# A change to a kernel

A Trainium2 kernel in Tile for eight cores. Each change is traced through the code before it is run; then its result is given, and at the end why.

## The inputs

From the reference program:

~~~python
kernel_name = 'mk_perceiver_d1_seqx_r2_171e0f'
~~~

The reference program's inputs, by name, type and shape, before any split over the cores:

~~~text
x: bfloat16 [16, 64, 512]
ctx_1024: bfloat16 [16, 1601, 512]
L0_xattn_Wq: bfloat16 [512, 512]
L0_xattn_Wk: bfloat16 [512, 512]
L0_xattn_Wv: bfloat16 [512, 512]
L0_xattn_Wp: bfloat16 [512, 512]
L0_xattn_bp: bfloat16 [512]
L0_attn_Wq: bfloat16 [512, 512]
L0_attn_bq: bfloat16 [512]
L0_attn_Wk: bfloat16 [512, 512]
L0_attn_bk: bfloat16 [512]
L0_attn_Wv: bfloat16 [512, 512]
L0_attn_bv: bfloat16 [512]
L0_attn_Wo: bfloat16 [512, 512]
L0_attn_bo: bfloat16 [512]
L0_ffn_W_fc: bfloat16 [2048, 512]
L0_ffn_W_proj: bfloat16 [512, 2048]
~~~

## The kernel

This version passes the check below.

~~~python
from fractions import Fraction
import ml_dtypes
import numpy as np
import concourse.bass as bass
from concourse import mybir
from concourse.kernels.custom_comms.operand import DstId, remote_transfer
from concourse.libnrt import CoreAddress, get_dma_mask_from_physical, logical_to_physical_core_id
from concourse.masks import make_identity
B3 = ("core_a", "core_b", "hbm")
BF = mybir.dt.bfloat16
F32 = mybir.dt.float32
AF = mybir.ActivationFunctionType
OP = mybir.AluOpType
NH, HD, D, NQ, NK, NB = 16, 32, 512, 64, 1601, 2
FF = 2048
EPS = 1e-5
SC = HD ** -0.5
def input_shard_spec():
    return {"x": (B3, None, None), "ctx_1024": (B3, None, None)}
def lif_thresholds(beta=Fraction(9, 10), thr=Fraction(1), steps=5):
    pieces = [(None, None, Fraction(0), Fraction(0), 0)]
    for _ in range(steps):
        new = []
        for lo, hi, a, c, n in pieces:
            cuts = [lo]
            if a > 0:
                t = (thr - c) / a
                if (lo is None or t > lo) and (hi is None or t < hi):
                    cuts.append(t)
            cuts.append(hi)
            for l, h in zip(cuts, cuts[1:]):
                fired = (a > 0 and l is not None and a * l + c >= thr) or (a == 0 and c > thr)
                a2, c2 = beta * a + 1, beta * c - (thr if fired else 0)
                t = (thr - c2) / a2
                if (l is None or t > l) and (h is None or t < h):
                    new.append((l, t, a2, c2, n))
                    new.append((t, h, a2, c2, n + 1))
                else:
                    new.append((l, h, a2, c2, n + (l is not None and a2 * l + c2 >= thr)))
        pieces = new
    out = []
    for (_, h, _, _, n), (l, _, _, _, m) in zip(pieces, pieces[1:]):
        assert h == l and m >= n
        out += [float(h)] * (m - n)
    assert len(out) == steps and pieces[0][4] == 0
    return out
def tables():
    bf = ml_dtypes.bfloat16
    bias = -(2.0 ** np.linspace(-4.0, -0.3, NH))[:, None] * np.arange(NQ)[None, :]
    E = np.repeat(np.exp(bias).reshape(2, 2, 4, NQ).transpose(1, 3, 0, 2).reshape(128, 8)[:, :, None], HD, axis=2).astype(bf)
    ind = np.zeros((4, 128), bf)
    ali = np.zeros((4, 4, 2, NQ), bf)
    for half in range(2):
        a = np.stack([np.stack([bias[4 * (2 * gh + half) + r] for gh in range(2)]) for r in range(4)]) / SC
        hi = a.astype(bf)
        ali[half], ali[2 + half] = hi, (a - hi.astype(np.float64)).astype(bf)
        ind[half, half * 64:half * 64 + 64] = ind[2 + half, half * 64:half * 64 + 64] = 1
    sel = np.zeros((128, 2, NQ), bf)
    for r in range(4):
        for gh in range(2):
            sel[32 * r + gh, gh, :] = 1
    return {"E": E, "ind": ind, "ali": ali, "sel": sel}
def kernel(tc, ins, outs):
    nc = tc.nc
    PS = bass.MemoryType.PSUM
    x, ctx = ins["x"], ins["ctx_1024"]
    cf = ctx.rearrange("b s d -> (b s) d")
    xf = x.rearrange("b s d -> (b s) d")
    taus = lif_thresholds()
    consts = tables()
    with (
        tc.tile_pool(name="w", bufs=1) as wp,
        tc.tile_pool(name="work", bufs=1) as wk,
        tc.tile_pool(name="pt", bufs=3) as ptp,
        tc.tile_pool(name="pm", bufs=3, space=PS) as pm,
        tc.tile_pool(name="pa", bufs=1, space=PS) as pa,
    ):
        nc.scalar.preload_act_table_set("natural_log_exp_and_others")
        def wload(name, shape=(128, 4, 512)):
            return wp.tile(list(shape), BF, name=name)
        yT = wload("yT", (128, 4, NB * NK + 14))
        ytail = wload("ytail", (128, 4, 16))
        x_all = wload("x_all", (128, 512))
        x_row = wload("x_row", (64, 2, 512))
        Wk, Wv, Wq, Wp = (wload(n) for n in ("Wk", "Wv", "Wq", "Wp"))
        aq, ak, av, ao = (wload(n) for n in ("aqT", "akT", "avT", "aoT"))
        fc = wload("fcT", (128, 4, FF))
        pj = wload("pjT", (128, 16, 512))
        bpr, bor = wload("bpr", (64, 512)), wload("bor", (64, 512))
        bq, bk, bv = (wload(n, (128, 4)) for n in ("bq", "bk", "bv"))
        E, ind, ali, sel = (wload(n, c.shape) for n, c in consts.items())
        def natural(w):
            return w.rearrange("(k p) e -> p k e", p=128)
        def tr(out, in_):
            nc.sync.dma_start_transpose(out=out, in_=in_)
        def ytr(a, b):
            tr(yT[:, :, a:b], cf[a:b, :])
        wk_in = natural(ins["L0_xattn_Wk"])
        nc.scalar.dma_start(out=Wk[:, :, 0:256], in_=wk_in[:, :, 0:256])
        ytr(0, 256)
        nc.scalar.dma_start(out=Wk[:, :, 256:512], in_=wk_in[:, :, 256:512])
        ytr(256, 512)
        nc.scalar.dma_start(out=x_all[:], in_=xf)
        nc.scalar.dma_start(out=Wv[:], in_=natural(ins["L0_xattn_Wv"]))
        ytr(512, 1024)
        nc.scalar.dma_start(out=Wq[:], in_=natural(ins["L0_xattn_Wq"]))
        for a, b in ((1024, 1616), (1616, 2128), (2128, 2640), (2640, 3200)):
            ytr(a, b)
        tr(ytail[:], cf[3186:3202, :])
        nc.gpsimd.tensor_copy(yT[:, :, 3200:3202], ytail[:, :, 14:16])
        nc.sync.dma_start(out=Wp[:], in_=natural(ins["L0_xattn_Wp"]))
        nc.sync.dma_start(out=x_row[:], in_=x.rearrange("b s d -> s b d"))
        nc.sync.dma_start(out=bpr[:], in_=ins["L0_xattn_bp"][:].partition_broadcast(64))
        nc.sync.dma_start(out=bor[:], in_=ins["L0_attn_bo"][:].partition_broadcast(64))
        for t, (n, c) in zip((E, ind, ali, sel), consts.items()):
            nc.sync.dma_start(out=t[:], in_=nc.inline_tensor(c, name="tbl_" + n)[:])
        with nc.allow_non_contiguous_dma(reason="small bias columns"):
            for t, n in ((bq, "bq"), (bk, "bk"), (bv, "bv")):
                nc.sync.dma_start(out=t[:], in_=ins["L0_attn_" + n].rearrange("(k p) -> p k", p=128))
        for t, n in ((aq, "Wq"), (ak, "Wk"), (av, "Wv"), (ao, "Wo")):
            tr(t[:], ins["L0_attn_" + n][:, :])
        for i in range(4):
            tr(fc[:, :, i * 512:(i + 1) * 512], ins["L0_ffn_W_fc"][i * 512:(i + 1) * 512, :])
        for i in range(4):
            tr(pj[:, i * 4:(i + 1) * 4, :], ins["L0_ffn_W_proj"][:, i * 512:(i + 1) * 512])
        ident = wload("ident", (128, 128))
        make_identity(nc, ident[:])
        ones = wload("ones", (128, 32))
        nc.gpsimd.memset(ones[:], 1.0)
        epsc = wp.tile([128, 1], F32, name="epsc")
        nc.gpsimd.memset(epsc[:], EPS)
        negm = wload("negm", (128, 4, 32))
        nc.gpsimd.memset(negm[:], 0.0)
        def mm(shape, dtype=F32, tag="mm"):
            return pm.tile(list(shape), dtype, tag=tag, name=tag)
        turn = [""]
        def wtile(shape, dtype, tag):
            tag = tag + turn[0]
            return wk.tile(list(shape), dtype, tag=tag, name=tag)
        def ln_apply_T(X, mv, n, tag, then=lambda: None):
            rs = wtile([n, 2], F32, "rs")
            nc.scalar.activation(rs[:, 0:1], mv[:, 1:2], AF.Ln, bias=epsc[:n, :])
            nc.scalar.activation(rs[:, 1:2], rs[:, 0:1], AF.Exp, scale=-0.5)
            xn = wtile([n, 512], BF, "xn" + tag)
            for c in range(2):
                nc.vector.tensor_scalar(xn[:, c * 256:(c + 1) * 256], X[c], mv[:, 0:1], rs[:, 1:2], OP.subtract, OP.mult)
            then()
            yield
            tp = mm([128, 4, n], BF)
            for k in range(4):
                nc.tensor.transpose(tp[:, k, :], xn[:, k * 128:(k + 1) * 128], ident[:n, :n])
            xT = wtile([128, 4, n], BF, "xT" + tag)
            nc.vector.tensor_copy(xT[:], tp[:])
            return xT
        def recip(out, in_, tag):
            l = wtile([128, 256], F32, tag)
            nc.scalar.activation(l[:], in_, AF.Ln)
            nc.scalar.activation(out, l[:], AF.Exp, scale=-1.0)
        KT = wload("KT", (128, 4, NK))
        V = wload("V", (128, 13, 512))
        QT = wload("QT", (128, 4, 128))
        res = wload("res", (128, 2, 256))
        def kproj(b, c):
            k0 = b * NK + c * 512
            k1 = min(k0 + 512, (b + 1) * NK)
            parts = [(k0, k1)] if b or c else [(0, 256), (256, 512)]
            for g2 in ((0, 1), (2, 3)):
                for a, e in parts:
                    for g in g2:
                        p = mm([128, 512])
                        for k in range(4):
                            nc.tensor.matmul(p[:, :e - a], lhsT=Wk[:, k, g * 128:(g + 1) * 128], rhs=yT[:, k, a:e], start=k == 0, stop=k == 3)
                        (nc.scalar.copy if g == 3 else nc.vector.tensor_copy)(KT[:, g, a - b * NK:e - b * NK], p[:, :e - a])
                        yield
        def vproj(b, t):
            k0 = b * NK + t * 128
            n = min(128, (b + 1) * NK - k0)
            p = mm([128, 512])
            for k in range(4):
                nc.tensor.matmul(p[:n, :], lhsT=yT[:, k, k0:k0 + n], rhs=Wv[:, k, :], start=k == 0, stop=k == 3)
            (nc.scalar.copy if t % 2 else nc.vector.tensor_copy)(V[:n, t, :], p[:n, :])
        def scores(b, ts):
            sc = pa.tile([128, 4, 512], F32, tag="sc", name="sc")
            for i, t in enumerate(ts):
                k0 = t * 128
                n = min(128, NK - k0)
                for g in range(4):
                    for r in range(4):
                        nc.tensor.matmul(sc[:n, r, i * 256 + g * 64:i * 256 + g * 64 + 64], lhsT=KT[r * 32:(r + 1) * 32, g, k0:k0 + n],
                                         rhs=QT[r * 32:(r + 1) * 32, g, b * 64:(b + 1) * 64], start=True, stop=True, tile_position=(r * 32, 0))
            n = min(128, NK - ts[0] * 128)
            pt = ptp.tile([128, 4, 512], BF, tag="pt", name="pt")
            w = 256 * len(ts)
            nc.scalar.activation(pt[:n, :, :w], sc[:n, :, :w], AF.Exp, scale=SC)
            if len(ts) == 1:
                return pt, pt
            ps = ptp.tile([128, 4, 256], BF, tag="ps", name="ps")
            nc.vector.tensor_add(ps[:], pt[:, :, 0:256], pt[:, :, 256:512])
            return pt, ps
        def pv(b, ts, pts, acc):
            pt, ps = pts
            for i, t in enumerate(ts):
                n = min(128, NK - t * 128)
                last = t == 12
                for g in range(4):
                    for r in range(4):
                        h = 4 * g + r
                        nc.tensor.matmul(acc[r * 32:(r + 1) * 32, g * 64:(g + 1) * 64], lhsT=V[:n, t, h * 32:(h + 1) * 32],
                                         rhs=pt[:n, r, i * 256 + g * 64:i * 256 + (g + 1) * 64], start=t == 0 and g == 0, stop=last,
                                         tile_position=(0, r * 32), skip_group_check=True)
            for r in range(4):
                nc.tensor.matmul(acc[r * 32:(r + 1) * 32, 256:512], lhsT=ones[:n, :], rhs=ps[:n, r, 0:256],
                                 start=False, stop=last, tile_position=(0, r * 32), skip_group_check=True)
        accs, fill = {}, []
        def xattn(b):
            pend = None
            for c in range(7):
                ts = [2 * c, 2 * c + 1] if c < 6 else [12]
                if b == 0 and c < 2:
                    yield from kproj(0, c)
                elif c % 2 == 0 and (b or c > 2):
                    yield from kproj(b, c // 2)
                if b == 0 and c == 0:
                    pro = prologue()
                    for t in range(4):
                        next(pro, None)
                        vproj(b, t)
                elif b or c > 1:
                    for t in ts:
                        vproj(b, t)
                        yield
                pt = scores(b, ts)
                if pend:
                    if b not in accs:
                        accs[b] = pa.tile([128, 512], F32, tag="acc", name="acc")
                    pv(b, *pend, accs[b])
                yield c == 6 or None
                pend = (ts, pt)
            pv(b, *pend, accs[b])
            yield
        bo2 = wp.tile([64, 512], F32, name="bo2")
        bvr = wload("bvr", (128, 4, 64))
        def prologue():
            st = wtile([128, 6], F32, "st")
            nc.vector.bn_stats(st[:], x_all[:])
            mv = wtile([128, 2], F32, "mv")
            nc.vector.bn_aggr(mv[:], st[:])
            xT = yield from ln_apply_T([x_all[:, 0:256], x_all[:, 256:512]], mv, 128, "a")
            yield
            p = mm([128, 4, 128])
            for g in range(4):
                for k in range(4):
                    nc.tensor.matmul(p[:, g, :], lhsT=Wq[:, k, g * 128:(g + 1) * 128], rhs=xT[:, k, :], start=k == 0, stop=k == 3)
            nc.vector.tensor_copy(QT[:], p[:])
            yield
        def side():
            nc.gpsimd.tensor_copy(bvr[:], bv[:].unsqueeze(2).to_broadcast([128, 4, 64]))
            p = mm([64, 512])
            for k in range(4):
                nc.tensor.matmul(p[:], lhsT=bvr[:, k, :], rhs=ao[:, k, :], start=k == 0, stop=k == 3)
            nc.vector.tensor_add(bo2[:], p[:], bor[:])
        def two_banks(n, w):
            t = pa.tile([128, 4, 512], F32, tag="sc", name="sc")
            return [t[:n, i, 0:w] for i in range(2)]
        def out_proj(aT, W, add, split, banks=None):
            w = 512 // split
            X = banks or [mm([64, w])[:] for _ in range(split)]
            st = wtile([64, split, 6], F32, "st2")
            for c in range(split):
                for i, a in enumerate(add):
                    nc.tensor.matmul(X[c], lhsT=ident[:64, :64], rhs=a[:, c * w:(c + 1) * w], start=i == 0, stop=False)
            yield
            for c in range(split):
                for g in range(4):
                    nc.tensor.matmul(X[c], lhsT=aT[:, g, :], rhs=W[:, g, c * w:(c + 1) * w], start=False, stop=g == 3)
                nc.vector.bn_stats(st[:, c, :], X[c])
            mv = wtile([64, 2], F32, "mv2")
            nc.vector.bn_aggr(mv[:], st[:].rearrange("p a b -> p (a b)"))
            return [X[c * split // 2][:, c * 256 % w:c * 256 % w + 256] for c in range(2)] + X, mv
        def v4(ap):
            return ap.rearrange("p (g q) -> p g q", g=4)
        def tail(b):
            acc = accs[b]
            aT = wtile([128, 4, 64], BF, "aT")
            rec = wtile([128, 256], F32, "rec")
            recip(rec[:], acc[:, 256:512], "lns")
            nc.vector.tensor_tensor(aT[:], v4(acc[:, 0:256]), v4(rec[:]), OP.mult)
            x1, mv = yield from out_proj(aT, Wp, [x_row[:, b, :], bpr[:]], 1)
            x1s = wtile([64, 512], F32, "x1s")
            x1h, x1l = (wtile([64, 512], BF, n) for n in ("x1h", "x1l"))
            n1 = yield from ln_apply_T(x1, mv, 64, "b", lambda: nc.scalar.copy(x1s[:], x1[2]))
            nc.gpsimd.tensor_add(x1s[:], x1s[:], bo2[:])
            nc.gpsimd.tensor_copy(x1h[:], x1s[:])
            nc.gpsimd.tensor_sub(x1l[:], x1s[:], x1h[:])
            yield
            qk = []
            for w, bias, nm in ((aq, bq, "q2"), (ak, bk, "k2")):
                p = mm([128, 4, 64])
                for g in range(4):
                    for k in range(4):
                        nc.tensor.matmul(p[:, g, :], lhsT=w[:, k, g * 128:(g + 1) * 128], rhs=n1[:, k, :], start=k == 0, stop=k == 3)
                t = wtile([128, 4, 64], BF, nm)
                nc.vector.tensor_tensor(t[:], p[:], bias[:].unsqueeze(2).to_broadcast([128, 4, 64]), OP.add)
                qk.append(t)
            yield
            sq = pa.tile([128, 4, 512], F32, tag="sc", name="sc")
            for r in range(4):
                nc.tensor.matmul(sq[:, r, 0:128], lhsT=ind[:], rhs=ali[:, r, :, :], start=True, stop=False, skip_group_check=True)
            for g in range(4):
                for r in range(4):
                    h0 = (g % 2) * 64
                    nc.tensor.matmul(sq[h0:h0 + 64, r, (g // 2) * 64:(g // 2) * 64 + 64], lhsT=qk[0][r * 32:(r + 1) * 32, g, :], rhs=qk[1][r * 32:(r + 1) * 32, g, :],
                                     start=False, stop=True, tile_position=(r * 32, h0), skip_group_check=True)
            nc.vector.tensor_reduce(negm[:, :, 0:2], sq[:, :, 0:128].rearrange("p r (c k) -> p r c k", c=2), mybir.AxisListType.X, OP.max, negate=True)
            p = mm([128, 256])
            for k in range(4):
                for b2 in range(2):
                    nc.tensor.matmul(p[b2 * 64:(b2 + 1) * 64, :], lhsT=n1[:, k, :], rhs=av[:, k, :].rearrange("p (a b e) -> p b a e", a=2, b=2)[:, b2],
                                     start=k == 0, stop=k == 3, tile_position=(0, b2 * 64), skip_group_check=True)
            v2 = wtile([128, 8, HD], BF, "v2")
            nc.vector.tensor_tensor(v2[:], p[:].rearrange("p (h d) -> p h d", h=8), E[:], OP.mult)
            yield
            mp = mm([128, 128], BF)
            nc.tensor.transpose(mp[:], negm[:].rearrange("p r c -> p (r c)"), ident[:])
            mT = wtile([128, 128], BF, "mT")
            nc.vector.tensor_copy(mT[:], mp[:])
            sc = pa.tile([128, 4, 512], F32, tag="sc", name="sc")
            hs = [(a, b2, r) for a in range(2) for b2 in range(2) for r in range(4)]
            for a, b2, r in hs:
                nc.tensor.matmul(sc[b2 * 64:(b2 + 1) * 64, r, a * 64:(a + 1) * 64], lhsT=qk[1][r * 32:(r + 1) * 32, 2 * a + b2, :], rhs=qk[0][r * 32:(r + 1) * 32, 2 * a + b2, :],
                                 start=a == 0, stop=False, tile_position=(r * 32, b2 * 64), skip_group_check=True)
            for a, b2, r in hs:
                nc.tensor.matmul(sc[b2 * 64:(b2 + 1) * 64, r, a * 64:(a + 1) * 64], lhsT=sel[r * 32:(r + 1) * 32, a, :], rhs=mT[r * 32:(r + 1) * 32, b2 * 64:(b2 + 1) * 64],
                                 start=False, stop=True, tile_position=(r * 32, b2 * 64), skip_group_check=True)
            p2 = wtile([128, 4, 128], BF, "p2")
            nc.scalar.activation(p2[:], sc[:, :, 0:128], AF.Exp, scale=SC)
            yield
            o = pa.tile([128, 4, 512], F32, tag="sc", name="sc")
            for bank, lhs in ((2, E), (0, v2)):
                for a, b2, r in hs:
                    nc.tensor.matmul(o[r * 32:(r + 1) * 32, bank + b2, a * 64:(a + 1) * 64], lhsT=lhs[b2 * 64:(b2 + 1) * 64, a * 4 + r, :], rhs=p2[b2 * 64:(b2 + 1) * 64, r, a * 64:(a + 1) * 64],
                                     start=True, stop=True, tile_position=(b2 * 64, r * 32), skip_group_check=True)
            oT = wtile([128, 4, 64], BF, "oT")
            rec = wtile([128, 2, 128], F32, "rec2")
            ln2 = wtile([128, 2, 128], F32, "ln2")
            nc.scalar.activation(ln2[:], o[:, 2:4, 0:128], AF.Ln)
            nc.scalar.activation(rec[:], ln2[:], AF.Exp, scale=-1.0)
            nc.vector.tensor_tensor(oT[:].rearrange("p (a b) q -> p b a q", a=2), o[:, 0:2, 0:128].rearrange("p b (a q) -> p b a q", a=2),
                                    rec[:].rearrange("p b (a q) -> p b a q", a=2), OP.mult)
            x2, mv = yield from out_proj(oT, ao, [x1h[:], x1l[:]], b + 1)
            x5 = wtile([128, 256], F32, "x5")
            n2 = yield from ln_apply_T(x2, mv, 64, "c", lambda: [nc.scalar.mul(x5[c * 64:(c + 1) * 64, :], x2[c], 5.0) for c in range(2)])
            yield
            hT = wtile([128, 16, 64], BF, "hT")
            ys = []
            def ffn1(f4):
                p = mm([128, 4, 64])
                for f in range(4):
                    ff = f4 * 4 + f
                    for k in range(4):
                        nc.tensor.matmul(p[:, f, :], lhsT=fc[:, k, ff * 128:(ff + 1) * 128], rhs=n2[:, k, :], start=k == 0, stop=k == 3)
                rl = wtile([128, 4, 64], F32, "rl")
                nc.scalar.activation(rl[:], p[:], AF.Relu)
                nc.vector.tensor_tensor(hT[:, f4 * 4:(f4 + 1) * 4, :], rl[:], p[:], OP.mult)
            def ffn2(f4):
                if f4 == 0:
                    if b == 0:
                        y0 = mm([128, 256])
                    ys.extend([y0[:, c * 128:(c + 1) * 128] for c in range(2)] if b == 0 else two_banks(128, 128))
                for c, y in enumerate(ys):
                    for f in range(f4 * 4, f4 * 4 + 4):
                        for hf in range(2):
                            c0 = hf * 256 + c * 128
                            nc.tensor.matmul(y[hf * 64:(hf + 1) * 64, :], lhsT=hT[:, f, :], rhs=pj[:, f, c0:c0 + 128], start=f == 0 and (b or c) == b, stop=f == 15,
                                             tile_position=(0, hf * 64), skip_group_check=True)
            for stage, f4 in ((ffn1, 0), (ffn1, 1), (ffn1, 2), (ffn2, 0), (ffn1, 3), (ffn2, 1), (ffn2, 2)):
                stage(f4)
                yield
            ffn2(3)
            for tau in taus:
                for c, y in enumerate(ys):
                    xs = x5[:, c * 128:(c + 1) * 128]
                    nc.vector.scalar_tensor_tensor(xs, y, tau, xs, OP.is_gt, OP.add)
            for c in range(2):
                nc.vector.tensor_scalar(res[:, b, c * 128:(c + 1) * 128], x5[:, c * 128:(c + 1) * 128], 0.2, None, OP.mult)
            yield
        warm = wload("warm", (128, 512))
        nc.vector.memset(warm[:], 0.0)
        every = wload("every", (128, 8, 512))
        nc.gpsimd.memset(every[:], 0.0)
        of = outs[0].rearrange("(r b) s (h c) -> h s r b c", b=2, h=2)
        def send(cc, b):
            slot = cc.sems[b]
            cs = slice(b * 256, (b + 1) * 256)
            for arm in tc.SwitchCoreId([mybir.EngineType.Pool], n=128):
                rank = arm.logical % 8
                phys = [logical_to_physical_core_id(arm.logical - rank + r, arm.node_id_4) for r in range(8)]
                if rank == 0:
                    nc.gpsimd.tensor_copy(every[:, 0, cs], res[:, b, :])
                    if b == 0:
                        cc.wait_entry_barrier(synchronizes=[every[:, 1:8, :]])
                    n = sum(get_dma_mask_from_physical(p, phys[0]).bit_count() for p in phys[1:])
                    cc.wait_inc(slot, n, acquire=[every[:, 1:8, cs]])
                else:
                    to = CoreAddress.from_physical(phys[0])
                    cc.remote_dma_fused([remote_transfer(
                        dst_ids=[DstId(rid=to.rid, pnc=to.pnc)], dma_engine_mask=get_dma_mask_from_physical(phys[rank], phys[0]),
                        remote_sem=slot.sem, src=res[:, b, :], dst=every[:, rank, cs])])
        def store(b):
            for h in range(2):
                nc.sync.dma_start(out=of[h, :, :, b, :], in_=every[h * 64:(h + 1) * 64, :, b * 256:(b + 1) * 256])
        PE = {mybir.EngineType.PE}
        with tc.manual_schedule(engines=PE):
            pw = mm([128, 512])
            for _ in range(8):
                nc.tensor.matmul(pw[:], lhsT=warm[:, 0:128], rhs=warm[:], start=True, stop=True)
            u0, u1 = xattn(0), xattn(1)
            for mark in u0:
                if mark:
                    break
            next(u1)
            next(u0)
            side()
            t0, t1 = tail(0), tail(1)
            def step(t, k):
                turn[0] = k
                more = next(t, False) is None
                turn[0] = ""
                return more
            for i, mark in enumerate(u1, 1):
                for _ in range([1, 4, 9, 10, 11, 13, 22, 24, 28].count(i)):
                    step(t0, "0")
                if mark:
                    break
            i = 0
            for k in ['0', 'e', '1', '0', '1', 'f', '0', '0', '0', '0', 'd3', '1', 'd4', '1', '0', '1', 'd2', '1', '0', 'd3', '1', 'd8', '1', 'd18', '1', 'd4', '1', '1', '1', '1']:
                if k in "01":
                    step((t0, t1)[int(k)], k)
                elif k == "e":
                    next(u1)
                elif k == "f":
                    fill.append(pa.tile([128, 512], F32, tag="acc", name="acc"))
                    nc.tensor.matmul(fill[0][:, 256:512], lhsT=warm[:, 0:128], rhs=warm[:, 0:256], start=True, stop=True, skip_group_check=True)
                else:
                    for _ in range(int(k[1:])):
                        nc.tensor.matmul(fill[0][:, 256:512], lhsT=warm[:, 0:128], rhs=warm[:, 0:256], start=False, stop=True, skip_group_check=True)
            while step(t0, "0"):
                pass
        with tc.collective(replica_groups=[list(range(8))], shared_outs=[every[:, 1:8, :]], sems=2) as cc:
            send(cc, 0)
            with tc.manual_schedule(engines=PE):
                while step(t1, "1"):
                    pass
            send(cc, 1)
        store(0)
        store(1)
~~~

## The check

Each version is built for the chip and then run in the instruction-level simulator with its race detector on. The run must end, and the outputs must be finite and agree with the reference within bounds. A version can fail by a data race, a semaphore race, a deadlock, NaN or inf, wrong values, a read of memory that it has not written, or a refusal by the build. The simulator fills memory that was never written with NaN and refuses most reads of bytes that still belong to an earlier tile. Tile gives a tile its slot at its first write; tiles of one tag take their slots in the order in which the code first writes them, while other ready work may be reordered; a deadlock over slots is found when the kernel is built.

## Change 1, to the kernel above

~~~diff
--- before.py
+++ after.py
@@ -15,6 +15,7 @@
 FF = 2048
 EPS = 1e-5
 SC = HD ** -0.5
+SUM_RANGE = 1e13
 def input_shard_spec():
     return {"x": (B3, None, None), "ctx_1024": (B3, None, None)}
 def lif_thresholds(beta=Fraction(9, 10), thr=Fraction(1), steps=5):
@@ -142,6 +143,7 @@
             nc.scalar.activation(rs[:, 0:1], mv[:, 1:2], AF.Ln, bias=epsc[:n, :])
             nc.scalar.activation(rs[:, 1:2], rs[:, 0:1], AF.Exp, scale=-0.5)
             xn = wtile([n, 512], BF, "xn" + tag)
+            live[tag] = xn
             for c in range(2):
                 nc.vector.tensor_scalar(xn[:, c * 256:(c + 1) * 256], X[c], mv[:, 0:1], rs[:, 1:2], OP.subtract, OP.mult)
             then()
@@ -179,7 +181,7 @@
             for k in range(4):
                 nc.tensor.matmul(p[:n, :], lhsT=yT[:, k, k0:k0 + n], rhs=Wv[:, k, :], start=k == 0, stop=k == 3)
             (nc.scalar.copy if t % 2 else nc.vector.tensor_copy)(V[:n, t, :], p[:n, :])
-        def scores(b, ts):
+        def scores(b, ts, shift=None):
             sc = pa.tile([128, 4, 512], F32, tag="sc", name="sc")
             for i, t in enumerate(ts):
                 k0 = t * 128
@@ -187,7 +189,10 @@
                 for g in range(4):
                     for r in range(4):
                         nc.tensor.matmul(sc[:n, r, i * 256 + g * 64:i * 256 + g * 64 + 64], lhsT=KT[r * 32:(r + 1) * 32, g, k0:k0 + n],
-                                         rhs=QT[r * 32:(r + 1) * 32, g, b * 64:(b + 1) * 64], start=True, stop=True, tile_position=(r * 32, 0))
+                                         rhs=QT[r * 32:(r + 1) * 32, g, b * 64:(b + 1) * 64], start=True, stop=shift is None, tile_position=(r * 32, 0))
+                        if shift:
+                            nc.tensor.matmul(sc[:n, r, i * 256 + g * 64:i * 256 + g * 64 + 64], lhsT=shift[0][r * 32:(r + 1) * 32, g, :n],
+                                             rhs=shift[1][r * 32:(r + 1) * 32, :], start=False, stop=True, tile_position=(r * 32, 0))
             n = min(128, NK - ts[0] * 128)
             pt = ptp.tile([128, 4, 512], BF, tag="pt", name="pt")
             w = 256 * len(ts)
@@ -211,7 +216,10 @@
             for r in range(4):
                 nc.tensor.matmul(acc[r * 32:(r + 1) * 32, 256:512], lhsT=ones[:n, :], rhs=ps[:n, r, 0:256],
                                  start=False, stop=last, tile_position=(0, r * 32), skip_group_check=True)
-        accs, fill = {}, []
+        accs, fill, live = {}, [], {}
+        bad = wp.tile([128, 1], BF, name="bad")
+        nc.gpsimd.memset(bad[:], 0.0)
+        flag = wp.tile([1, 1], mybir.dt.int32, name="flag")
         def xattn(b):
             pend = None
             for c in range(7):
@@ -238,6 +246,31 @@
                 pend = (ts, pt)
             pv(b, *pend, accs[b])
             yield
+        def xattn_max(b):
+            nm = wtile([64, 4, 32], BF, "nm")
+            nc.vector.memset(nm[:], 0.0)
+            part = wtile([64, 4], F32, "part")
+            for g in range(4):
+                for r in range(4):
+                    for j in range(4):
+                        w = min(512, NK - j * 512)
+                        p = mm([64, 512])
+                        nc.tensor.matmul(p[:, :w], lhsT=QT[r * 32:(r + 1) * 32, g, b * 64:(b + 1) * 64], rhs=KT[r * 32:(r + 1) * 32, g, j * 512:j * 512 + w],
+                                         start=True, stop=True, tile_position=(r * 32, 0))
+                        nc.vector.tensor_reduce(part[:, j:j + 1], p[:, :w], mybir.AxisListType.X, OP.max)
+                    nc.vector.tensor_reduce(nm[:, r, g:g + 1], part[:], mybir.AxisListType.X, OP.max, negate=True)
+            mp = mm([128, 64], BF)
+            nc.tensor.transpose(mp[:], nm[:].rearrange("q r c -> q (r c)"), ident[:64, :64])
+            mT = wtile([128, 64], BF, "nmT")
+            nc.vector.tensor_copy(mT[:], mp[:])
+            rows = wtile([128, 4], F32, "rows")
+            nc.vector.tensor_reduce(rows[:], ident[:].rearrange("p (r c) -> p c r", r=4)[:, 0:4, :], mybir.AxisListType.X, OP.add)
+            pick = wtile([128, 4, 128], BF, "pick")
+            nc.vector.tensor_copy(pick[:], rows[:].unsqueeze(2).to_broadcast([128, 4, 128]))
+            accs[b] = pa.tile([128, 512], F32, tag="acc", name="acc")
+            for c in range(7):
+                ts = [2 * c, 2 * c + 1] if c < 6 else [12]
+                pv(b, ts, scores(b, ts, (pick, mT)), accs[b])
         bo2 = wp.tile([64, 512], F32, name="bo2")
         bvr = wload("bvr", (128, 4, 64))
         def prologue():
@@ -279,12 +312,18 @@
             return [X[c * split // 2][:, c * 256 % w:c * 256 % w + 256] for c in range(2)] + X, mv
         def v4(ap):
             return ap.rearrange("p (g q) -> p g q", g=4)
-        def tail(b):
+        def tail(b, redo=False):
             acc = accs[b]
             aT = wtile([128, 4, 64], BF, "aT")
             rec = wtile([128, 256], F32, "rec")
             recip(rec[:], acc[:, 256:512], "lns")
             nc.vector.tensor_tensor(aT[:], v4(acc[:, 0:256]), v4(rec[:]), OP.mult)
+            if not redo:
+                ext = wtile([128, 2], F32, "ext")
+                nc.vector.tensor_reduce(ext[:, 0:1], acc[:, 256:512], mybir.AxisListType.X, OP.max)
+                nc.vector.tensor_reduce(ext[:, 1:2], acc[:, 256:512], mybir.AxisListType.X, OP.min)
+                nc.vector.scalar_tensor_tensor(bad[:], ext[:, 0:1], SUM_RANGE, bad[:], OP.is_gt, OP.add)
+                nc.vector.scalar_tensor_tensor(bad[:], ext[:, 1:2], 1.0 / SUM_RANGE, bad[:], OP.is_lt, OP.add)
             x1, mv = yield from out_proj(aT, Wp, [x_row[:, b, :], bpr[:]], 1)
             x1s = wtile([64, 512], F32, "x1s")
             x1h, x1l = (wtile([64, 512], BF, n) for n in ("x1h", "x1l"))
@@ -293,6 +332,10 @@
             nc.gpsimd.tensor_copy(x1h[:], x1s[:])
             nc.gpsimd.tensor_sub(x1l[:], x1s[:], x1h[:])
             yield
+            if b and not redo:
+                nbad = mm([1, 1])
+                nc.tensor.matmul(nbad[:], lhsT=bad[:], rhs=ones[:, 0:1], start=True, stop=True)
+                nc.vector.tensor_copy(flag[:], nbad[:])
             qk = []
             for w, bias, nm in ((aq, bq, "q2"), (ak, bk, "k2")):
                 p = mm([128, 4, 64])
@@ -349,6 +392,7 @@
                                     rec[:].rearrange("p b (a q) -> p b a q", a=2), OP.mult)
             x2, mv = yield from out_proj(oT, ao, [x1h[:], x1l[:]], b + 1)
             x5 = wtile([128, 256], F32, "x5")
+            live["x5"] = x5
             n2 = yield from ln_apply_T(x2, mv, 64, "c", lambda: [nc.scalar.mul(x5[c * 64:(c + 1) * 64, :], x2[c], 5.0) for c in range(2)])
             yield
             hT = wtile([128, 16, 64], BF, "hT")
@@ -432,23 +476,47 @@
                     step(t0, "0")
                 if mark:
                     break
-            i = 0
-            for k in ['0', 'e', '1', '0', '1', 'f', '0', '0', '0', '0', 'd3', '1', 'd4', '1', '0', '1', 'd2', '1', '0', 'd3', '1', 'd8', '1', 'd18', '1', 'd4', '1', '1', '1', '1']:
-                if k in "01":
-                    step((t0, t1)[int(k)], k)
-                elif k == "e":
-                    next(u1)
-                elif k == "f":
-                    fill.append(pa.tile([128, 512], F32, tag="acc", name="acc"))
-                    nc.tensor.matmul(fill[0][:, 256:512], lhsT=warm[:, 0:128], rhs=warm[:, 0:256], start=True, stop=True, skip_group_check=True)
+            def play(seq):
+                for k in seq:
+                    if k in "01":
+                        step((t0, t1)[int(k)], k)
+                    elif k == "e":
+                        next(u1)
+                    elif k == "f":
+                        fill.append(pa.tile([128, 512], F32, tag="acc", name="acc"))
+                        warmup(1)
+                    else:
+                        warmup(int(k[1:]))
+            def warmup(n):
+                for i in range(n):
+                    nc.tensor.matmul(fill[-1][:, 256:512], lhsT=warm[:, 0:128], rhs=warm[:, 0:256], start=True, stop=True, skip_group_check=True)
+            play(['0', 'e', '1', '0', '1', 'f', '0', '0', '0', '0', 'd3', '1', 'd4', '1', '0', '1', 'd2', '1', '0', 'd3', '1', 'd8', '1'])
+        unsafe = nc.values_load(flag[0:1, 0:1], min_val=0, max_val=512)
+        xn1, x51 = live["c"], live["x5"]
+        with tc.If(unsafe > 0):
+            turn[0] = "0"
+            for b in (1, 0):
+                if b == 0:
+                    for c in range(4):
+                        for _ in kproj(0, c):
+                            pass
+                    for t in range(13):
+                        vproj(0, t)
+                xattn_max(b)
+                t = tail(b, True)
+                if b:
+                    for _ in range(8):
+                        next(t)
+                    nc.vector.tensor_copy(xn1[:], live["c"][:])
+                    nc.vector.tensor_copy(x51[:], live["x5"][:])
                 else:
-                    for _ in range(int(k[1:])):
-                        nc.tensor.matmul(fill[0][:, 256:512], lhsT=warm[:, 0:128], rhs=warm[:, 0:256], start=False, stop=True, skip_group_check=True)
-            while step(t0, "0"):
-                pass
+                    for _ in t:
+                        pass
+            turn[0] = ""
         with tc.collective(replica_groups=[list(range(8))], shared_outs=[every[:, 1:8, :]], sems=2) as cc:
             send(cc, 0)
             with tc.manual_schedule(engines=PE):
+                play(['f', 'd18', '1', 'd4', '1', '1', '1', '1'])
                 while step(t1, "1"):
                     pass
             send(cc, 1)
~~~

### Trace

1. Diff in order.
 - `SUM_RANGE = 1e13`: a constant.
 - `live[tag] = xn`: a Python record of the xn tile.
 - `scores(b, ts, shift=None)`: optional second matmul per (g, r) into `sc`, operands `shift[0]` and `shift[1]`.
 - `live`, `bad` [128,1] BF, `flag` [1,1] int32, in pool `w`.
 - `xattn_max`: tags `nm`, `part`, `nmT`, `rows`, `pick`, plus `mm`, `acc`, `sc`.
 - `tail(b, redo)`: `ext` [128,2], updates of `bad`; for b=1 a `nbad` tile of tag `mm` and the write of `flag`; `live["x5"]`.
 - Schedule: the list is split into two `play` calls, `while step(t0, "0")` is removed, `values_load` and `tc.If` come between, the fill matmuls become `start=True`.

2. Does t0 still finish without its drain loop? Yields of `tail`: 1 out_proj, 2 ln "b", 3 after x1l, 4 qk, 5 v2, 6 p2, 7 out_proj, 8 ln "c", 9 after n2, 10 to 16 the seven ffn stages, 17 after the write of `res`. For u1, c=0 gives 4+2+1=7 yields, c=1 gives 3, and so on to 30 after c=5; c=6 gives 4+1, then the mark at 36. One `next(u1)` came earlier, so i runs to 35 and all nine counts up to 28 fire. The first `play` holds eight '0' entries: 9+8=17. Yield 17 lies after the `res[:, 0, ...]` writes, so `send(cc, 0)` reads finished bytes.

3. Where does t1 stand at the If? The first `play` holds eight '1' entries: two before 'f', then after d3, d4, '0', d2, d3, d8. It is paused at yield 8, in ln "c", with xn and x5 written and the transposes still to come. The redo's `for _ in range(8): next(t)` reaches the same point, since the skipped `if not redo` parts contain no yield. After resuming, t1 reads only xn, x5, `ident`, weights and tiles still to be allocated; the redo replaces exactly xn1 and x51.

4. Does `live["c"]` name t1's tile when captured? t0 passes ln "c" at its step 8, at i=24 of the u1 loop; t1 passes at the last '1'. The last writer is t1, for `live["x5"]` too. In the redo turn is "0", so the tags are `xnc0` and `x50`, distinct from `xnc1` and `x51`. The copy sources do not alias their targets.

5. `acc` has one slot. accs[0]'s readers, now including the two `ext` reductions, sit in t0's step 1 at i=1. accs[1]'s first write is the pv of c=1, several `next(u1)` later. accs[1] is read in t1's step 1, which precedes 'f'. fill[0]'s last write is d8, before the If. Inside the If accs[1] is new, read by tail(1), then accs[0] is new, read by tail(0). The second `play` opens with 'f', taking a fresh tile, and `fill[-1]` selects it. Had fill[0] been used after the If, the slot would cycle; the new 'f' closes that.

6. `mm` has three slots. At t1's step 4, t0's y0 is held (steps 13 to 17). x1 was released after step 2 and tp after step 3, so nbad, q2 and k2 share two slots, each evacuated by VectorE at once. t1's pair of X tiles comes at step 7, after t0's step 17 has read y0 for the last time. No cycle forms. In `xattn_max` each p is reduced before the slot returns.

7. `bad`: memset by GpSimd, then four `scalar_tensor_tensor` updates, all traced before the nbad matmul (t0 step 1, t1 step 1, then t1 step 4). ext[:, 0:1] and ext[:, 1:2] are each written just before being read. The sum over 128 partitions is at most 4×128=512, equal to `max_val=512`. Operands are bf16 [128,1] against ones[:, 0:1], output [1,1] fp32 in PSUM; VectorE converts it to int32 in SBUF. The accumulator `bad` is an elementwise output holding small integers exact in bf16. `values_load` reads `flag` after that write, and Tile orders it.

8. Legality in the redo. `rows` is an fp32 sum of ident viewed [128,4,4], giving 1 where p%32==c. `pick` spreads it to [128,4,128]. `nm` [64,4,32] is zeroed, its columns 0 to 3 filled with −max; transposed it gives mp [128,64], row 32r+g. The shift matmul contracts 32 rows at row group r and adds −max of head (g, r). The last w is 1601−1536=65.

9. Does the added matmul in `scores` break accumulation? The first has `start=True, stop=False`, and the very next adds to the same columns of bank r before another start touches that bank. The Trainium skill's PSUM page says a `first_mm` clears bits over the whole bank and quadrants, not data, so finished columns survive. Different row tiles r write different banks of `sc`. Without shift, `stop=shift is None` is True as before.

10. KT and V in the redo: b=1 runs first, while they hold batch 1; for b=0 they are rebuilt from yT, which nothing overwrites. `kproj(0, c)` for c=0 to 3 and 13 `vproj` calls cover all 1601 keys. tail(0, True) runs to its end and rewrites res[:, 0].

11. Fill matmuls with `start=True`: they overwrite columns 256 to 511 of a tile that nobody reads; warm is zero and written. The second set stands in the inner manual schedule, on PE alone.

12. Space: added tiles are about 1.5 KiB per partition (pick 1024, nm 256, nmT 128, small ones). The sum is near 200,000 bytes against about 212,992 usable. PSUM stays 3+4+1=8 banks.

13. Values: with sums inside 1e−13 to 1e13 the branch is skipped and the main path's arithmetic is unchanged; if taken, the shifted softmax is mathematically equal. The lowering of `values_load` and the If is not printed; nothing visible conflicts with it.

14. No fault was found. The riskiest access is the read of `res[:, 0]` after the drain loop's removal, closed by the 9+8=17 steps; next is the `acc` slot across the If, closed by the new 'f'. The forecast is a pass, the remaining doubt lying in how the conditional block is built.

Verdict before the run: it passes the check (chance of passing: 77 in 100).

### Result

The version passed the check.

## Why change 1 passed

A near version deadlocked:

~~~text
concourse.bass_interp.DeadlockException: Deadlock detected!
Tile acc_2430 (needed by I-2210, BassTileConditionalBlock from kernel.py::496) is waiting for a slot of tag 'acc' (without tag= or offset=, a tile's tag is its name) of pool 'pa' (bufs=1); all of that tag's slots are held by acc_1866.
If the tiles on a line above must be live at the same time, raise bufs= for their tag or give some of them another tag.
Core 0, ins I-4809, BassTileSwitchBlock from kernel.py::439 deadlocked waiting for instruction I-4804, InstTensorScalarPtr from kernel.py::429 to complete in instruction I-4809
[cut]
~~~

From that version to this one:

~~~diff
--- before.py
+++ after.py
@@ -490,5 +490,5 @@
             def warmup(n):
                 for i in range(n):
-                    nc.tensor.matmul(fill[0][:, 256:512], lhsT=warm[:, 0:128], rhs=warm[:, 0:256], start=True, stop=True, skip_group_check=True)
+                    nc.tensor.matmul(fill[-1][:, 256:512], lhsT=warm[:, 0:128], rhs=warm[:, 0:256], start=True, stop=True, skip_group_check=True)
             play(['0', 'e', '1', '0', '1', 'f', '0', '0', '0', '0', 'd3', '1', 'd4', '1', '0', '1', 'd2', '1', '0', 'd3', '1', 'd8', '1'])
         unsafe = nc.values_load(flag[0:1, 0:1], min_val=0, max_val=512)
@@ -517,5 +517,5 @@
             send(cc, 0)
             with tc.manual_schedule(engines=PE):
-                play(['d18', '1', 'd4', '1', '1', '1', '1'])
+                play(['f', 'd18', '1', 'd4', '1', '1', '1', '1'])
                 while step(t1, "1"):
                     pass
~~~

The `acc` tag has one slot (`bufs=1`), and the easiest break is across `with tc.If(unsafe > 0):`. The block's `xattn_max` allocates `accs[b] = pa.tile([128, 512], F32, tag="acc", name="acc")`, so the slot must be free before the block can start.

The tile made by the first 'f' is then the holder. Its last access is the 'd8' batch inside the first `play`, ahead of the block. After the block, `play(['f', 'd18', '1', 'd4', '1', '1', '1', '1'])` takes a fresh tile, and `fill[-1]` writes that one. Both lines are needed.

The near version shows what they prevent. There the second list had no 'f' and `warmup` wrote `fill[0]`, so 'd18' and 'd4' kept the old tile live past the block. The message says acc_2430, needed by I-2210, a conditional block, waits for the tag's slot held by acc_1866. By the code, acc_1866 is the first fill tile: the other earlier `acc` tiles, `accs[0]` and `accs[1]`, are last read in the first steps of `t0` and `t1`, before 'f'. The block waits for the slot, and the tile's last matmuls come after the block. The waiting SwitchBlock, I-4809, is likely downstream: a send waiting for a `tensor_scalar`.

The rule, from the message and the code: a one-slot tile used on both sides of a conditional that allocates the same tag can never be released in time when the later use has to come after the block, as 'd4' does here behind the step of `t1`.

On a chip. No chip run of this version is shown, and a pass in the simulator leaves that open.

The trace in hindsight. The forecast was right. Step 5 decided it: it foresaw that `fill[0]` used after the If would cycle the slot, and closed that with the new 'f' and `fill[-1]`. Recounted and holding: 9+8=17 steps for t0, t1 paused at its eighth yield, 36 yields of u1 up to the mark, 3+4+1=8 banks, and the bound 4×128=512.

Step 14 put the `res[:, 0]` read ahead of the `acc` slot; the near run shows the slot was the live danger. Step 13 left the lowering of `values_load` and the If as an open doubt; the pass settles that it builds and simulates. Whether the check's inputs entered the redo branch is not shown, so its values remain not run as far as the result tells.

To carry over. When a conditional block that allocates from a one-slot tag is placed in the middle of a schedule, check that every earlier tile of that tag has its last access before the block, and that later uses take a new tile.
